# A change to a kernel

A Trainium2 kernel in Tile for eight cores. Each change is traced through the code before it is run; then its result is given, and at the end why.

## The inputs

From the reference program:

~~~python
kernel_name = 'mk_adaln_ffn_d1_seqx_r4_ca6032'
~~~

The reference program's inputs, by name, type and shape, before any split over the cores:

~~~text
x: bfloat16 [8, 512, 256]
cond_256: bfloat16 [8, 64]
L0_cond_q_right: bfloat16 [4, 64]
L0_cond_spectral_gate: bfloat16 [1, 1, 1, 64]
L0_ffn_W_in: bfloat16 [256, 256]
L0_ffn_b_in: bfloat16 [256]
L0_ffn_W_gate: bfloat16 [256, 8]
L0_ffn_b_gate: bfloat16 [8]
L0_ffn_W1: bfloat16 [8, 256, 1024]
L0_ffn_b1: bfloat16 [8, 1024]
L0_ffn_W2: bfloat16 [8, 1024, 256]
L0_ffn_b2: bfloat16 [8, 256]
L0_ffn_W_out: bfloat16 [256, 256]
L0_ffn_b_out: bfloat16 [256]
~~~

## The kernel

This version passes the check below. Lines that stand in the diff are not repeated here, as marked.

~~~python
import concourse.bass as bass
import concourse.tile as tile
from concourse import mybir
BF = mybir.dt.bfloat16
F16 = mybir.dt.float16
F32 = mybir.dt.float32
I32 = mybir.dt.int32
# ... lines 8 to 19 stand in the diff
    return {"x": (("core_a", "core_b", "hbm"), None, None)}
def kernel(tc, ins, outs):
    nc = tc.nc
    out = outs[0]
    ins = {k: v[:] for k, v in ins.items()}
    x = ins["x"]
    V, S, G, PE, SP = nc.vector, nc.scalar, nc.gpsimd, nc.tensor, nc.sync
    with (
        tc.sbuf_pool(name="const", bufs=1) as cp,
        tc.psum_pool(name="acc", bufs=1) as ap,
    ):
        r13 = cp.tile([13, 64], BF, name="r13")
        x_sb = cp.tile([128, 4, 256], BF, name="x_sb")
        win = cp.tile([128, 2, 256], BF, name="win")
        wgate = cp.tile([128, 2, 8], BF, name="wgate")
        rows = cp.tile([1, 520], BF, name="rows")
        binb = cp.tile([128, 256], BF, name="binb")
        b1 = cp.tile([8, 1024], BF, name="b1")
        b2 = cp.tile([8, 256], BF, name="b2")
        wout = cp.tile([128, 2, 256], BF, name="wout")
        SP.dma_start(out=r13[0:8], in_=ins["cond_256"])
        S.dma_start(out=r13[8:12], in_=ins["L0_cond_q_right"])
        SP.dma_start(out=r13[12:13], in_=ins["L0_cond_spectral_gate"].rearrange("a b c d -> (a b c) d"))
        SP.dma_start(out=x_sb[:], in_=x[0].rearrange("(i p) d -> p i d", p=128))
        S.dma_start(out=win[:], in_=ins["L0_ffn_W_in"].rearrange("(k p) c -> p k c", p=128))
        S.dma_start(out=wgate[:], in_=ins["L0_ffn_W_gate"].rearrange("(k p) c -> p k c", p=128))
        S.dma_start(out=rows[:, 0:256], in_=ins["L0_ffn_b_in"].unsqueeze(0))
        S.dma_start(out=rows[:, 256:264], in_=ins["L0_ffn_b_gate"].unsqueeze(0))
        SP.dma_start(out=binb[:], in_=ins["L0_ffn_b_in"].unsqueeze(0).to_broadcast([128, 256]))
        S.dma_start(out=b1[:], in_=ins["L0_ffn_b1"])
        S.dma_start(out=b2[:], in_=ins["L0_ffn_b2"])
        S.dma_start(out=wout[:], in_=ins["L0_ffn_W_out"].rearrange("(k p) c -> p k c", p=128))
        S.dma_start(out=rows[:, 264:520], in_=ins["L0_ffn_b_out"].unsqueeze(0))
        W1 = cp.tile([128, 8 * 2048], BF, name="w1")
        W2 = cp.tile([128, 8 * 2048], BF, name="w2")
        sm = cp.tile([13, 45], BF, name="sm")
        G.memset(sm[:], 0.0)
        for base, row0, table in ((0, 0, LSEL), (16, 8, RSEL)):
            for k, st, step, n, sign in table:
                v = sm[:, base + st : base + st + step * (n - 1) + 1 : step]
                G.affine_select(out=v, in_=v, pattern=[[0, n]], compare_op=ALU.not_equal, fill=float(sign), base=-(row0 + k), channel_multiplier=1)
        G.affine_select(out=sm[:, 32:45], in_=sm[:, 32:45], pattern=[[-1, 13]], compare_op=ALU.not_equal, fill=1.0, base=1, channel_multiplier=1)
        G.affine_select(out=sm[:, 32:33], in_=sm[:, 32:33], pattern=[[0, 1]], compare_op=ALU.not_equal, fill=1.0, base=-12, channel_multiplier=1)
        ident = cp.tile([128, 128], BF, name="ident")
        V.memset(ident[:], 0.0)
        G.affine_select(out=ident[:], in_=ident[:], pattern=[[-1, 128]], compare_op=ALU.not_equal, fill=1.0, base=0, channel_multiplier=1)
        ones = cp.tile([128, 128], BF, name="ones")
        V.memset(ones[:], 1.0)
        half = cp.tile([128, 2], F32, name="half")
        V.memset(half[:], -0.5)
        warm = cp.tile([128, 1], F32, name="warm")
        S.activation(warm[:], half[:, 0:1], ACT.Exp)
        identd = cp.tile([128, 64], BF, name="identd")
# ... lines 73 to 104 stand in the diff
            pq = ps([128, 61], F32, "b0")
            for h in range(2):
                o = pq[64 * h : 64 * h + 64]
                PE.matmul(o[:, 0:8], lhsT=r13[:], rhs=sm[:, 16:32].rearrange("p (k j h) -> p h k j", h=2, j=2)[:, h], start=True, stop=True)
                PE.matmul(o[:, 8:24], lhsT=r13[:], rhs=sm[:, 0:16], start=True, stop=True)
                PE.matmul(o[:, 24:37], lhsT=r13[:], rhs=sm[:, 32:45], start=True, stop=True)
                PE.matmul(o[:, 37:45], lhsT=r13[:], rhs=sm[:, 0:16].rearrange("p (k h j) -> p h k j", h=2, j=4)[:, h], start=True, stop=True)
                PE.matmul(o[:, 45:61], lhsT=r13[:], rhs=sm[:, 16:32], start=True, stop=True)
            cf = cp.tile([128, 61], F32, name="cf")
            V.tensor_copy(cf[:], pq[:])
            sq = cp.tile([128, 12], F32, name="sq")
            ss = cp.tile([128, 2], F32, name="ss")
            V.tensor_mul(sq[:], cf[:, 25:37], cf[:, 25:37])
            prod = cp.tile([128, 2, 2, 4, 4], F32, name="prod")
            V.tensor_mul(
                prod[:, 0],
                cf[:, 8:24].rearrange("p (i k) -> p i k", k=4).unsqueeze(1).to_broadcast([128, 2, 4, 4]),
                cf[:, 0:8].rearrange("p (k j) -> p j k", j=2).unsqueeze(2).to_broadcast([128, 2, 4, 4]),
            )
            V.reduce_sum(ss[:, 0:1], sq[:, 0:8], axis=AX.X)
            V.reduce_sum(ss[:, 1:2], sq[:, 8:12], axis=AX.X)
            V.tensor_mul(
                prod[:, 1],
                cf[:, 37:45].rearrange("p (i k) -> p i k", k=4).unsqueeze(2).to_broadcast([128, 2, 4, 4]),
                cf[:, 45:61].rearrange("p (k j) -> p j k", j=4).unsqueeze(1).to_broadcast([128, 2, 4, 4]),
            )
            V.tensor_scalar_add(ss[:], ss[:], 1e-8)
            rs = cp.tile([128, 2], F32, name="rs")
            G.tensor_tensor(out=rs[:], in0=ss[:], in1=half[:], op=ALU.pow)
            A = cp.tile([128, 16], F32, name="A")
            V.reduce_sum(A[:], prod[:].rearrange("p a b c k -> p (a b c) k"), axis=AX.X)
            scl = cp.tile([128, 1], F32, name="scl")
            V.scalar_tensor_tensor(out=scl[:], in0=rs[:, 0:1], scalar=rs[:, 1:2], in1=cf[:, 24:25], op0=ALU.mult, op1=ALU.mult)
            AA = cp.tile([128, 16], F32, name="AA")
            V.tensor_scalar_mul(AA[:], A[:], scl[:])
            winT = cp.tile([128, 2, 256], BF, name="winT")
            pt = ps([128, 512], BF, "b1")
            for c in range(2):
                for k in range(2):
                    PE.transpose(pt[:, 256 * c + 128 * k : 256 * c + 128 * k + 128], win[:, k, 128 * c : 128 * c + 128], ident[:])
            S.copy(winT[:].rearrange("p a b -> p (a b)"), pt[:])
            xT = cp.tile([128, 2, 512], BF, name="xT")
            for k in range(2):
                pt = ps([128, 512], BF, f"a{k}")
                for i in range(4):
                    PE.transpose(pt[:, 128 * i : 128 * i + 128], x_sb[:, i, 128 * k : 128 * k + 128], ident[:])
                S.copy(xT[:, k, :], pt[:])
            pg = ps([128, 4, 8], F32, "c0")
            for h in range(2):
                for j in range(4):
                    for c in range(2):
                        PE.matmul(pg[64 * h : 64 * h + 64, j, :], lhsT=winT[:, c, 64 * j : 64 * j + 64], rhs=wgate[:, c, :], start=(c == 0), stop=(c == 1))
            wg1 = cp.tile([128, 4, 8], F32, name="wg1")
            S.copy(wg1[:], pg[:])
            pbi = ps([128, 2, 128], F32, "b1")
            for c in range(2):
                PE.matmul(pbi[:, c, :], lhsT=rows[:, 128 * c : 128 * c + 128], rhs=ones[0:1, :], start=True, stop=True)
            binc = cp.tile([128, 2, 128], BF, name="binc")
            S.copy(binc[:], pbi[:])
            plb = ps([128, 8], F32, "c1")
            PE.matmul(plb[:], lhsT=ones[0:1, :], rhs=rows[:, 256:264], start=True, stop=False)
            for c in range(2):
                PE.matmul(plb[:], lhsT=binc[:, c, :], rhs=wgate[:, c, :], start=False, stop=(c == 1))
            lbias = cp.tile([128, 8], F32, name="lbias")
            S.copy(lbias[:], plb[:])
            prw = cp.tile([128, 2, 8, 4], F32, name="prw")
            V.tensor_mul(
                prw[:],
                AA[:, 0:8].rearrange("p (k j) -> p k j", j=4).unsqueeze(2).to_broadcast([128, 2, 8, 4]),
                wg1[:].rearrange("p j e -> p e j").unsqueeze(1).to_broadcast([128, 2, 8, 4]),
            )
            wlf = cp.tile([128, 2, 8], F32, name="wlf")
            V.reduce_sum(wlf[:], prw[:], axis=AX.X)
            wl = cp.tile([128, 2, 2, 8], BF, name="wl")
            V.tensor_copy(wl[:, 0], wlf[:])
            V.tensor_sub(wl[:, 1], wlf[:], wl[:, 0])
            Tb = cp.tile([128, 8, 64], BF, name="Tb")
            for n in range(8):
                if n % 2:
                    S.mul(Tb[:, n, :], identd[:], AA[:, 8 + n : 9 + n])
                else:
                    V.tensor_scalar_mul(Tb[:, n, :], identd[:], AA[:, 8 + n : 9 + n])
            Tbv = Tb[:].rearrange("p (k j) d -> p k (j d)", k=2)
            lg = ps([128, 4, 8], F32, "b0")
            for i in range(4):
                for k in range(2):
                    for q in range(2):
                        PE.matmul(lg[:, i, :], lhsT=xT[:, k, 128 * i : 128 * i + 128], rhs=wl[:, q, k, :], start=(k == 0 and q == 0), stop=(k == 1 and q == 1))
            pw = ps([128, 2, 256], F32, "c0")
            for j in range(2):
                for k in range(2):
                    PE.matmul(pw[:, j, :], lhsT=Tbv[:, k, 128 * j : 128 * j + 128], rhs=win[:, k, :], start=(k == 0), stop=(k == 1))
            weff = cp.tile([128, 2, 256], BF, name="weff")
            S.copy(weff[:], pw[:])
            lgs = cp.tile([128, 4, 8], F32, name="lgs")
            V.tensor_add(lgs[:], lg[:], lbias[:].unsqueeze(1).to_broadcast([128, 4, 8]))
            srt = cp.tile([128, 4, 8], F32, name="srt")
            for i in range(4):
# ... lines 203 to 237 stand in the diff
                for ii in range(2):
                    i = 2 * hf + ii
# ... lines 240 to 298 stand in the diff
            S.activation(ex[:], dl[:], ACT.Exp)
            G.tensor_mul(ex[:], ex[:], mask[:])
            den = cp.tile([128, 4], F32, name="den")
# ... lines 302 to 487 stand in the diff
        every = cp.tile([128, 8, 4, 256], BF, name="every")
        with tc.collective(replica_groups=[list(range(8))], shared_outs=[every[:]], sems=1) as cc:
            (recv,) = cc.sems
            inc = cc.remote_dma_broadcast_einops(
                every[:].rearrange("p r i d -> p r (i d)"), yo[:].rearrange("p i d -> p (i d)"), remote_sem=recv, repeat="R p f -> S p R f"
            )
            cc.wait_inc(recv, inc, acquire=[every[:]])
        for r in range(8):
            SP.dma_start(out=out[r].rearrange("(i p) d -> p i d", p=128), in_=every[:, r])
~~~

## The check

Each version is built for the chip and then run in the instruction-level simulator with its race detector on. The run must end, and the outputs must be finite and agree with the reference within bounds. A version can fail by a data race, a semaphore race, a deadlock, NaN or inf, wrong values, a read of memory that it has not written, or a refusal by the build. The simulator fills memory that was never written with NaN and refuses most reads of bytes that still belong to an earlier tile. Tile gives a tile its slot at its first write; tiles of one tag take their slots in the order in which the code first writes them, while other ready work may be reordered; a deadlock over slots is found when the kernel is built.

## Change 1, to the kernel above

~~~diff
--- before.py
+++ after.py
@@ -8,12 +8,9 @@
 ALU = mybir.AluOpType
 ACT = mybir.ActivationFunctionType
 AX = mybir.AxisListType
-BLK = 64
-NB = 23
-NBP = NB + 1
-NSLOT = NBP * BLK
-NG = NSLOT // 128
-AT = 3
+NG = 8
+CAP = 512
+NROT = 4
 LSEL = [(0, 0, 5, 4, 1), (1, 4, 10, 2, 1), (1, 1, 10, 2, -1), (2, 7, 1, 2, 1), (2, 2, 11, 2, -1), (3, 9, 3, 2, 1), (3, 3, 3, 2, -1)]
 RSEL = [(0, 0, 5, 4, 1), (1, 1, 13, 2, 1), (1, 4, 7, 2, -1), (2, 2, 5, 2, 1), (2, 8, 5, 2, -1), (3, 3, 6, 2, 1), (3, 6, 6, 2, -1)]
 def input_shard_spec():
@@ -73,32 +70,14 @@
         V.tensor_add(identd[:], ident[:, 0:64], ident[:, 64:128])
         tri = cp.tile([128, 128], BF, name="tri")
         G.affine_select(out=tri[:], in_=ones[:], pattern=[[1, 128]], compare_op=ALU.is_gt, fill=0.0, base=0, channel_multiplier=-1)
-        trii = cp.tile([8, 8], BF, name="trii")
-        G.affine_select(out=trii[:], in_=ones[0:8, 0:8], pattern=[[1, 8]], compare_op=ALU.is_ge, fill=0.0, base=0, channel_multiplier=-1)
-        tri64 = cp.tile([8, 8], BF, name="tri64")
-        V.tensor_scalar_mul(tri64[:], tri[0:8, 0:8], float(BLK))
-        thr = cp.tile([8, 7], F32, name="thr")
-        G.iota(thr[:], pattern=[[BLK, 7]], base=BLK, channel_multiplier=0, allow_small_or_imprecise_dtypes=True)
-        iob = cp.tile([8, NBP], F32, name="iob")
-        G.iota(iob[:], pattern=[[1, NBP]], base=0, channel_multiplier=0, allow_small_or_imprecise_dtypes=True)
-        thb = cp.tile([128, NBP], F32, name="thb")
-        G.iota(thb[:], pattern=[[BLK, NBP]], base=BLK, channel_multiplier=0, allow_small_or_imprecise_dtypes=True)
-        ios0 = cp.tile([128, BLK], F16, name="ios0")
-        G.iota(ios0[:], pattern=[[1, BLK]], base=1, channel_multiplier=0, allow_small_or_imprecise_dtypes=True)
-        rw = cp.tile([128, 4, NBP, 2], BF, name="rw")
-        G.iota(rw[:, :, :, 0], pattern=[[0, 4], [0, NBP]], base=0, channel_multiplier=1, allow_small_or_imprecise_dtypes=True)
-        rt = cp.tile([128, 4, 2], BF, name="rt")
-        G.memset(rt[:], 0.0)
-        for i in range(1, 4):
-            G.memset(rt[:, i, 0:1], 128.0 * i)
+        ra = cp.tile([128, 2, 4, 2], F16, name="ra")
+        for k in range(2):
+            G.iota(ra[:, k, :, 0], pattern=[[128, 4]], base=0, channel_multiplier=1, allow_small_or_imprecise_dtypes=True)
+        ios = cp.tile([128, 1024], F16, name="ios")
+        G.iota(ios[:], pattern=[[1, 1024]], base=1, channel_multiplier=0, allow_small_or_imprecise_dtypes=True)
         iot = cp.tile([128, 512], F16, name="iot")
         G.iota(iot[:], pattern=[[1, 512]], base=0, channel_multiplier=0, allow_small_or_imprecise_dtypes=True)
-        ios = cp.tile([128, NBP, BLK], F16, name="ios")
-        G.iota(ios[:].rearrange("p a b -> p (a b)"), pattern=[[1, NSLOT]], base=1, channel_multiplier=0, allow_small_or_imprecise_dtypes=True)
         po = [ap.tile([128, 2, 256], F32, name=f"po{h}") for h in range(2)]
-        sall = cp.tile([128, NG, 4, 2, BLK], BF, name="sall")
-        s0 = sall[:, 0, :, 0, :]
-        xs = [cp.tile([128, 2, BLK], BF, name=f"xs{q}") for q in range(2)]
         with tc.psum_pool(name="ps", bufs=1) as pp:
             def ps(shape, dt, tag):
                 return pp.tile(shape, dt, name=tag, tag=tag)
@@ -203,35 +182,18 @@
                 V.max(out=srt[:, i, :], in_=lgs[:, i, :])
             mask = cp.tile([128, 4, 8], BF, name="mask")
             V.tensor_tensor(mask[:], lgs[:], srt[:, :, 1:2].to_broadcast([128, 4, 8]), op=ALU.is_ge)
-            sp0 = ps([128, 4], F32, "c1")
-            PE.matmul(sp0[:], lhsT=tri[:], rhs=mask[:, :, 0], start=True, stop=False)
-            for j in range(3):
-                PE.matmul(sp0[:, j + 1 : 4], lhsT=ones[:], rhs=mask[:, j : j + 1, 0].to_broadcast([128, 3 - j]), start=False, stop=False)
-            PE.matmul(sp0[:], lhsT=ones[0:1, :], rhs=ones[0:1, 0:4], start=False, stop=True)
             sl_ps = ps([128, 4, 8], F32, "b1")
             PE.matmul(sl_ps[:], lhsT=tri[:], rhs=mask[:], start=True, stop=False)
             for j in range(3):
                 PE.matmul(sl_ps[:, j + 1 : 4, :], lhsT=ones[:], rhs=mask[:, j : j + 1, :].to_broadcast([128, 3 - j, 8]), start=False, stop=False)
-            pc = ps([8, 1], F32, "b0")
+            PE.matmul(sl_ps[:].rearrange("p i e -> p (i e)"), lhsT=ones[0:1, :], rhs=ones[0:1, 0:32], start=False, stop=True)
+            pc = ps([128, 8], F32, "c1")
             for i in range(4):
-                PE.matmul(pc[:], lhsT=mask[:, i, :], rhs=ones[:, 0:1], start=(i == 0), stop=(i == 3))
-            sl0 = cp.tile([128, 4], F16, name="sl0")
-            V.tensor_mul(sl0[:], sp0[:], mask[:, :, 0])
-            junk = cp.tile([8, 7], F32, name="junk")
-            nbf = cp.tile([8, 1], F32, name="nbf")
-            cnt = cp.tile([8, 1], F32, name="cnt")
-            V.tensor_copy(cnt[:], pc[:])
-            V.tensor_tensor(
-                s0, ios0[:].unsqueeze(1).to_broadcast([128, 4, BLK]), sl0[:].unsqueeze(2).to_broadcast([128, 4, BLK]), op=ALU.is_equal
-            )
-            V.tensor_scalar(out=junk[:], in0=thr[:], scalar1=cnt[:], scalar2=1.0, op0=ALU.is_lt, op1=ALU.add, accum_out=nbf[:])
-            nbb = cp.tile([8, 128], BF, name="nbb")
-            V.tensor_copy(nbb[:], nbf[:].to_broadcast([8, 128]))
-            PE.matmul(sl_ps[:], lhsT=nbb[:], rhs=tri64[:].unsqueeze(1).to_broadcast([8, 4, 8]), start=False, stop=True)
-            pend = ps([1, 8], F32, "c1")
-            PE.matmul(pend[:], lhsT=nbb[:, 0:1], rhs=trii[:], start=True, stop=True)
-            pe_ = ps([8, 1], F32, "b0")
-            PE.matmul(pe_[:], lhsT=trii[:], rhs=nbb[:, 0:1], start=True, stop=True)
+                PE.matmul(pc[:], lhsT=ones[:], rhs=mask[:, i, :], start=(i == 0), stop=(i == 3))
+            icnt = cp.tile([1, 8], I32, name="icnt")
+            V.tensor_scalar_max(icnt[:], pc[0:1, :], 1.0)
+            sl = cp.tile([128, 4, 8], F32, name="sl")
+            V.tensor_mul(sl[:], sl_ps[:], mask[:])
             t_sb = cp.tile([128, 4, 256], BF, name="t_sb")
             for hf in range(2):
                 pt2 = ps([128, 2, 256], F32, f"a{hf}")
@@ -240,59 +202,31 @@
                     for k in range(2):
                         PE.matmul(pt2[:, ii, :], lhsT=xT[:, k, 128 * i : 128 * i + 128], rhs=weff[:, k, :], start=(k == 0), stop=(k == 1))
                     V.tensor_add(t_sb[:, i, :], pt2[:, ii, :], binb[:])
-            px0 = ps([128, 2, BLK], F32, "c0")
-            for h in range(2):
-                for i in range(4):
-                    PE.matmul(px0[:, h, :], lhsT=t_sb[:, i, 128 * h : 128 * h + 128], rhs=s0[:, i, :], start=(i == 0), stop=(i == 3))
-            S.copy(xs[0][:], px0[:])
-            sl = cp.tile([128, 4, 8], F32, name="sl")
-            V.scalar_tensor_tensor(out=sl[:], in0=sl_ps[:], scalar=1.0, in1=mask[:], op0=ALU.add, op1=ALU.mult)
-            base = cp.tile([8, 2], F32, name="base")
-            V.tensor_copy(base[:, 1:2], pe_[:])
-            ends = cp.tile([1, 8], F32, name="ends")
-            V.tensor_copy(ends[:], pend[:])
-            s12 = cp.tile([128, 4, 2], F32, name="s12")
-            ssum = cp.tile([128, 4], F32, name="ssum")
-            V.reduce_max(s12[:, :, 0], sl[:], axis=AX.X)
-            V.reduce_sum(ssum[:], sl[:], axis=AX.X)
-            V.tensor_sub(base[:, 0:1], base[:, 1:2], nbf[:])
-            ecmp = cp.tile([1, NBP, 7], F32, name="ecmp")
-            V.tensor_tensor(
-                ecmp[:], iob[0:1, :].unsqueeze(2).to_broadcast([1, NBP, 7]), ends[:, 0:7].unsqueeze(1).to_broadcast([1, NBP, 7]), op=ALU.is_ge
-            )
-            V.tensor_sub(s12[:, :, 1], ssum[:], s12[:, :, 0])
-            shp = [128, NBP, 4]
-            selc = cp.tile(shp, F32, name="selc")
-            seld = cp.tile(shp, F32, name="seld")
-            sel = cp.tile(shp, F16, name="sel")
-            V.tensor_tensor(selc[:], s12[:, :, 0].unsqueeze(1).to_broadcast(shp), thb[:].unsqueeze(2).to_broadcast(shp), op=ALU.is_le)
-            dsl = cp.tile([128, 4], F32, name="dsl")
-            V.tensor_sub(dsl[:], s12[:, :, 0], s12[:, :, 1])
-            eidx = cp.tile([1, NBP], F32, name="eidx")
-            V.reduce_sum(eidx[:], ecmp[:], axis=AX.X)
-            ge = cp.tile([8, NB], F32, name="ge")
-            oh = cp.tile([8, NB], BF, name="oh")
-            V.tensor_scalar(out=ge[:], in0=iob[:, 0:NB], scalar1=base[:, 0:1], scalar2=None, op0=ALU.is_ge)
-            V.tensor_mul(seld[:], selc[:], dsl[:].unsqueeze(1).to_broadcast(shp))
-            V.scalar_tensor_tensor(out=oh[:], in0=iob[:, 0:NB], scalar=base[:, 1:2], in1=ge[:], op0=ALU.is_lt, op1=ALU.mult)
-            eoff = cp.tile([1, NBP], I32, name="eoff")
-            V.tensor_scalar_mul(eoff[:], eidx[:], 2048.0)
-            V.tensor_add(sel[:], seld[:], s12[:, :, 1].unsqueeze(1).to_broadcast(shp))
-            for b in (1, 2):
-                V.tensor_tensor(
-                    sall[:, b // 2, :, b % 2, :], ios[:, b : b + 1, :].to_broadcast([128, 4, BLK]),
-                    sel[:, b, :].unsqueeze(2).to_broadcast([128, 4, BLK]), op=ALU.is_equal,
-                )
-            pb = ps([128, 10, NB], F32, "c1")
-            for t in range(8):
-                PE.matmul(pb[:, t, :], lhsT=b1[:, 128 * t : 128 * t + 128], rhs=oh[:], start=True, stop=True)
-            for c in range(2):
-                PE.matmul(pb[:, 8 + c, :], lhsT=b2[:, 128 * c : 128 * c + 128], rhs=oh[:], start=True, stop=True)
-            bblk = cp.tile([128, 10, NB], F32, name="bblk")
-            S.copy(bblk[:], pb[:])
             for i in range(4):
                 PE.matmul(po[i // 2][:, i % 2, :], lhsT=ident[:], rhs=x_sb[:, i, :], start=(i % 2 == 0), stop=False)
                 PE.matmul(po[i // 2][:, i % 2, :], lhsT=ones[0:1, :], rhs=rows[:, 264:520], start=False, stop=False)
+            pb = ps([128, 10, 8], F32, "c0")
+            for t in range(10):
+                src = b1[:, 128 * t : 128 * t + 128] if t < 8 else b2[:, 128 * t - 1024 : 128 * t - 896]
+                PE.matmul(pb[:, t, :], lhsT=src, rhs=ident[0:8, 0:8], start=True, stop=True)
+            bcol = cp.tile([128, 10, 8], F32, name="bcol")
+            S.copy(bcol[:], pb[:])
+            cnt = cp.tile([128, 8], F32, name="cnt")
+            incl = cp.tile([128, 8], F32, name="incl")
+            base = cp.tile([128, 8], F32, name="base")
+            ibase = cp.tile([1, 8], I32, name="ibase")
+            V.tensor_copy(cnt[:], pc[:])
+            V.tensor_tensor_scan(out=incl[:], data0=cnt[:], data1=cnt[:], initial=0.0, op0=ALU.add, op1=ALU.bypass)
+            V.tensor_sub(base[:], incl[:], cnt[:])
+            V.tensor_scalar_min(ibase[:], base[0:1, :], 1024.0)
+            slg = cp.tile([128, 4, 8], F32, name="slg")
+            V.tensor_mul(slg[:], mask[:], base[:].unsqueeze(1).to_broadcast([128, 4, 8]))
+            V.tensor_add(slg[:], slg[:], sl[:])
+            s12 = cp.tile([128, 2, 4], F32, name="s12")
+            ssum = cp.tile([128, 4], F32, name="ssum")
+            V.reduce_max(s12[:, 0], slg[:], axis=AX.X)
+            V.reduce_sum(ssum[:], slg[:], axis=AX.X)
+            V.tensor_sub(s12[:, 1], ssum[:], s12[:, 0])
             dl = cp.tile([128, 4, 8], F32, name="dl")
             G.tensor_sub(dl[:], lgs[:], srt[:, :, 0:1].to_broadcast([128, 4, 8]))
             ex = cp.tile([128, 4, 8], F32, name="ex")
@@ -302,186 +236,219 @@
             V.reduce_sum(den[:], ex[:], axis=AX.X)
             V.reciprocal(den[:], den[:])
             w1e = cp.tile([128, 4, 8], F32, name="w1e")
-            V.tensor_tensor(w1e[:], sl[:], s12[:, :, 0:1].to_broadcast([128, 4, 8]), op=ALU.is_equal)
+            V.tensor_tensor(w1e[:], slg[:], s12[:, 0].unsqueeze(2).to_broadcast([128, 4, 8]), op=ALU.is_equal)
             V.tensor_mul(w1e[:], w1e[:], ex[:])
             wm = cp.tile([128, 4], F32, name="wm")
             V.reduce_sum(wm[:], w1e[:], axis=AX.X)
-            w12 = cp.tile([128, 3, 4], F32, name="w12")
-            V.tensor_mul(w12[:, 0], wm[:], den[:])
-            V.tensor_scalar(out=w12[:, 1], in0=w12[:, 0], scalar1=-1.0, scalar2=1.0, op0=ALU.mult, op1=ALU.add)
-            V.tensor_sub(w12[:, 2], w12[:, 0], w12[:, 1])
-            wsel = cp.tile(shp, F32, name="wsel")
-            G.tensor_mul(wsel[:], selc[:], w12[:, 2].unsqueeze(1).to_broadcast(shp))
-            G.tensor_add(rw[:, :, :, 1].rearrange("p i b -> p b i"), wsel[:], w12[:, 1].unsqueeze(1).to_broadcast(shp))
-        mids = [cp.tile([128, 8, BLK], BF, name=f"mid{q}") for q in range(2)]
-        eo = cp.tile([128, 2, NSLOT], BF, name="eo")
+            V.tensor_mul(ra[:, 0, :, 1], wm[:], den[:])
+            V.tensor_scalar(out=ra[:, 1, :, 1], in0=ra[:, 0, :, 1], scalar1=-1.0, scalar2=1.0, op0=ALU.mult, op1=ALU.add)
+        se = [cp.tile([128, 4, CAP], BF, name=f"se{q}") for q in range(3)]
+        sab = cp.tile([128, 2, 4, 1024], BF, name="sab")
+        xs = [cp.tile([128, 2, CAP], BF, name=f"xs{q}") for q in range(2)]
+        mids = [cp.tile([128, 8, CAP], BF, name=f"mid{q}") for q in range(2)]
+        eo = cp.tile([128, 2, 1024 + CAP], BF, name="eo")
         Pm = [cp.tile([128, 512], BF, name=f"P{g}") for g in range(NG)]
         ys = [cp.tile([128, 256], BF, name=f"y{g}") for g in range(NG)]
         tkw = cp.tile([128, NG, 2], F32, name="tkw")
-        names = ["sW%d" % e for e in range(8)] + ["sC", "sS", "sX", "sMa", "sMd", "sA", "pA", "pD", "pX", "pE", "sE", "sT", "sP", "pT", "pY", "sY", "pC"]
+        names = [f"sW{j}" for j in range(16)] + ["sS", "sA", "sD", "sE0", "sE1", "pR", "pE", "sQ", "sT", "sP", "pC"]
         sem = {n: tc.alloc_semaphore(n) for n in names}
         with tc.psum_pool(name="ffn", bufs=1) as fp:
-            pma = fp.tile([128, 512], F32, name="pma")
-            pmd_ = fp.tile([128, 512], F32, name="pmd")
-            px = fp.tile([128, 2, 256], F32, name="px")
-            ptk = fp.tile([128, 2, 256], F32, name="ptk")
-            pe2 = fp.tile([128, 2, 256], F32, name="pe2")
-            py = fp.tile([128, 2, 256], F32, name="py")
-            pmd = pmd_[:, 0 : (8 - AT) * BLK].rearrange("p (t s) -> p t s", s=BLK)
+            rot = [fp.tile([128, 512], F32, name=f"rot{q}") for q in range(NROT)]
+            pe2 = [fp.tile([128, 512], F32, name=f"pe{h}") for h in range(2)]
+            prog, uses = [], []
+            def use(kind, a, t, eng):
+                prog.append(("use", len(uses)))
+                uses.append((kind, a, t, eng))
+            for h in range(2):
+                use("X", 0, h, "A")
+            for e in range(8):
+                for t in range(8):
+                    use("M", e, t, "D" if t % 2 else "A")
+                    if t >= 3:
+                        prog.append(("W", e, t - 3))
+                    if t in (4, 5) and e < 7:
+                        use("X", e + 1, t - 4, "A")
+                    if e == 2 and t == 7:
+                        use("T", 0, 0, "D")
+                for t in range(5, 8):
+                    prog.append(("W", e, t))
+            for g in range(NG):
+                use("Y", g, 0, "D" if g % 2 else "A")
+                if g >= 3:
+                    prog.append(("C", g - 3))
+            for g in range(NG - 3, NG):
+                prog.append(("C", g))
+            nth = {"A": 0, "D": 0}
+            order = []
+            for kind, a, t, eng in uses:
+                nth[eng] += 1
+                order.append((eng, nth[eng]))
+            at = {u[:3]: i for i, u in enumerate(uses)}
             done = {
-                (sem["pC"], NG): [W1, W2, eo, *xs, *mids, pma, pmd_, px, ptk, pe2, py, *po, sall, ios, sel, bblk, eoff, t_sb, wout, *ys, *Pm, iot, tkw, rw, rt],
+                (sem["pC"], NG): [W1, W2, eo, *xs, *mids, *rot, *pe2, *po, *se, sab, ios, iot, sl, s12, ra, bcol, icnt, ibase, t_sb, wout, *ys, *Pm, tkw],
             }
-            final = dict(
-                sC=8, sS=NB - 3, sX=NB - 1, sMa=NB, sMd=NB, sA=NB, pA=NB, pD=NB, pX=NB - 1, pE=NB, sE=NB,
-                sT=NG, sP=NG, pT=NG, pY=NG, sY=NG, **{f"sW{e}": 32 for e in range(8)},
-            )
+            final = dict(sS=8, sA=nth["A"], sD=nth["D"], sE0=8, sE1=8, pR=len(uses), pE=8, sQ=8, sT=1, sP=NG, **{f"sW{j}": 16 for j in range(16)})
             for n, v in final.items():
                 done[(sem[n], v)] = []
             with tc.tile_critical(name="ffn", done=done):
                 for e in range(8):
-                    sl_ = slice(2048 * e, 2048 * e + 2048)
-                    SP.dma_start(out=W1[:, sl_].rearrange("p (k c) -> p k c", k=2), in_=ins["L0_ffn_W1"][e].rearrange("(k p) c -> p k c", p=128)).then_inc(sem[f"sW{e}"], 16)
-                    SP.dma_start(out=W2[:, sl_].rearrange("p (k c) -> p k c", k=8), in_=ins["L0_ffn_W2"][e].rearrange("(k p) c -> p k c", p=128)).then_inc(sem[f"sW{e}"], 16)
+                    q = slice(2048 * e, 2048 * e + 2048)
+                    SP.dma_start(out=W1[:, q].rearrange("p (k c) -> p k c", k=2), in_=ins["L0_ffn_W1"][e].rearrange("(k p) c -> p k c", p=128)).then_inc(sem[f"sW{2 * e}"], 16)
+                    SP.dma_start(out=W2[:, q].rearrange("p (k c) -> p k c", k=8), in_=ins["L0_ffn_W2"][e].rearrange("(k p) c -> p k c", p=128)).then_inc(sem[f"sW{2 * e + 1}"], 16)
+                def shape(eng, e):
+                    n = eng.value_load(icnt[0:1, e : e + 1], min_val=1, max_val=CAP)
+                    r = eng.shape_register(e)
+                    eng.move_shape([r], [[(1, n)]])
+                    return r
+                def evac(eng, u, r):
+                    kind, a, t, _ = uses[u]
+                    eng.wait_ge(sem["pR"], u + 1)
+                    inc = sem["sA" if eng is S else "sD"]
+                    b = rot[u % NROT]
+                    if kind == "X":
+                        eng.activation(xs[a % 2][:, t, :].shape_from_register(r), b[:].shape_from_register(r), ACT.Copy).then_inc(inc, 1)
+                    elif kind == "M":
+                        o, i_ = mids[a % 2][:, t, :].shape_from_register(r), b[:].shape_from_register(r)
+                        if eng is S:
+                            eng.activation(o, i_, ACT.Relu, bias=bcol[:, t, a : a + 1]).then_inc(inc, 1)
+                        else:
+                            eng.tensor_scalar(out=o, in0=i_, scalar1=bcol[:, t, a : a + 1], scalar2=0.0, op0=ALU.add, op1=ALU.max).then_inc(inc, 1)
+                    elif kind == "T":
+                        eng.tensor_copy(tkw[:], b[:, 0 : 2 * NG].rearrange("p (g c) -> p g c", c=2)).then_inc(inc, 1)
+                    else:
+                        (eng.copy if eng is S else eng.tensor_copy)(ys[a][:], b[:, 0:256]).then_inc(inc, 1)
+                def evac_e(eng, e, h, r):
+                    o = eng.value_load(ibase[0:1, e : e + 1], min_val=0, max_val=1024)
+                    eng.wait_ge(sem["pE"], e + 1)
+                    dst = eo[:, h, bass.ds(o, CAP)].shape_from_register(r)
+                    src = pe2[h][:].shape_from_register(r)
+                    if eng is S:
+                        ii = eng.activation(dst, src, ACT.Identity, bias=bcol[:, 8 + h, e : e + 1])
+                    else:
+                        ii = eng.tensor_scalar(out=dst, in0=src, scalar1=bcol[:, 8 + h, e : e + 1], scalar2=None, op0=ALU.add)
+                    ii.then_inc(sem[f"sE{h}"], 1)
+                def mine(letter, e):
+                    return [u for u, (kind, a, t, eng) in enumerate(uses) if eng == letter and at_expert[u] == e]
+                at_expert, cur = {}, -1
+                for step in prog:
+                    if step[0] == "use":
+                        kind, a, t, eng = uses[step[1]]
+                        if kind == "M":
+                            cur = a
+                        if kind == "Y":
+                            cur = 8
+                        at_expert[step[1]] = cur
+                ra_ = [None] * 9
+                ra_[0] = shape(S, 0)
+                for u in mine("A", -1):
+                    evac(S, u, ra_[0])
                 for e in range(8):
-                    SP.wait_ge(sem[f"sW{e}"], 32)
-                    SP.sem_inc(sem["sC"], 1)
-                for b in range(3, NB):
+                    if e < 7:
+                        ra_[e + 1] = shape(S, e + 1)
+                    for u in mine("A", e):
+                        evac(S, u, ra_[uses[u][1]])
+                    evac_e(S, e, 0, ra_[e])
+                for u in mine("A", 8):
+                    evac(S, u, None)
+                def make_s(e, r):
+                    if e >= 3:
+                        V.wait_ge(sem["pR"], at[("X", e - 3, 1)] + 1)
                     for i in range(4):
-                        ii = G.tensor_scalar(out=sall[:, b // 2, i, b % 2, :], in0=ios[:, b, :], scalar1=sel[:, b, i : i + 1], scalar2=None, op0=ALU.is_equal)
+                        ii = V.tensor_scalar(
+                            out=se[e % 3][:, i, :].shape_from_register(r), in0=ios[:, 0:CAP].shape_from_register(r),
+                            scalar1=sl[:, i, e : e + 1], scalar2=None, op0=ALU.is_equal,
+                        )
                     ii.then_inc(sem["sS"], 1)
-                def evac_e(b):
-                    V.wait_ge(sem["pE"], b + 1)
-                    V.tensor_tensor(
-                        eo[:, :, BLK * b : BLK * b + BLK], pe2[:, :, 0:BLK], bblk[:, 8:10, b : b + 1].to_broadcast([128, 2, BLK]), op=ALU.add
-                    ).then_inc(sem["sE"], 1)
-                def tok_copy(g):
-                    V.wait_ge(sem["pT"], g + 1)
-                    n = 64 if g < NG - 1 else 0
-                    ii = V.tensor_copy(tkw[0:64, g, :], ptk[0:64, 0, 0:2])
-                    if n:
-                        ii = V.tensor_copy(tkw[64:128, g, :], ptk[64:128, 0, 2:4])
-                    ii.then_inc(sem["sT"], 1)
-                def make_P(g):
-                    V.wait_ge(sem["sT"], g + 1)
-                    n = 128 if g < NG - 1 else 64
+                def make_sab(k, i):
+                    V.tensor_scalar(out=sab[:, k, i, :], in0=ios[:], scalar1=s12[:, k, i : i + 1], scalar2=None, op0=ALU.is_equal).then_inc(sem["sQ"], 1)
+                def make_p(g):
+                    V.wait_ge(sem["sD"], order[at[("T", 0, 0)]][1])
                     V.tensor_scalar(
-                        out=Pm[g][0:n], in0=iot[0:n], scalar1=tkw[0:n, g, 0:1], scalar2=tkw[0:n, g, 1:2], op0=ALU.is_equal, op1=ALU.mult
+                        out=Pm[g][:], in0=iot[:], scalar1=tkw[:, g, 0:1], scalar2=tkw[:, g, 1:2], op0=ALU.is_equal, op1=ALU.mult
                     ).then_inc(sem["sP"], 1)
-                for b in range(NB):
-                    m = mids[b % 2]
-                    V.wait_ge(sem["pD"], b + 1)
-                    V.tensor_tensor(
-                        m[:, AT:8, :], pmd, bblk[:, AT:8, b : b + 1].to_broadcast([128, 8 - AT, BLK]), op=ALU.add
-                    ).then_inc(sem["sA"], 1)
-                    if b % 2 == 0 and b:
-                        tok_copy(b // 2 - 1)
-                    V.wait_ge(sem["sA"], b + 1)
-                    V.tensor_scalar_max(m[:, AT:8, :], m[:, AT:8, :], 0.0).then_inc(sem["sMd"], 1)
-                    if b % 2 == 0 and b:
-                        make_P(b // 2 - 1)
-                    if b:
-                        evac_e(b - 1)
-                tok_copy(NG - 1)
-                make_P(NG - 1)
-                evac_e(NB - 1)
-                def evac_y(g):
-                    n = 128 if g < NG - 1 else 64
-                    S.wait_ge(sem["pY"], g + 1)
-                    S.copy(ys[g][0:n], py[0:n, 0]).then_inc(sem["sY"], 1)
-                def relu(b):
-                    S.wait_ge(sem["pA"], b + 1)
-                    for t in range(AT):
-                        ii = S.activation(mids[b % 2][:, t, :], pma[:, BLK * t : BLK * t + BLK], ACT.Relu, bias=bblk[:, t, b : b + 1])
-                    ii.then_inc(sem["sMa"], 1)
-                def evac_x(b):
-                    S.wait_ge(sem["pX"], b)
-                    S.copy(xs[b % 2][:], px[:, :, 0:BLK]).then_inc(sem["sX"], 1)
-                relu(0)
-                evac_x(1)
-                for b in range(NB):
-                    if b + 1 < NB:
-                        relu(b + 1)
-                    if b + 2 < NB:
-                        evac_x(b + 2)
-                    if b >= 3 and b % 2:
-                        evac_y((b - 3) // 2)
-                evac_y(NG - 2)
-                evac_y(NG - 1)
-                def dispatch(b):
-                    for h in range(2):
+                rd = [None] * 9
+                for e in range(2):
+                    rd[e] = shape(V, e)
+                    make_s(e, rd[e])
+                extra = {0: [(make_sab, 0, i) for i in range(4)], 1: [(make_sab, 1, i) for i in range(4)]}
+                for g in range(NG):
+                    extra.setdefault(3 + g // 2, []).append((make_p, g))
+                for e in range(8):
+                    ex_ = list(extra.get(e, []))
+                    for n, u in enumerate(mine("D", e)):
+                        evac(V, u, rd[uses[u][1]])
+                        if ex_:
+                            f, *args = ex_.pop(0)
+                            f(*args)
+                        if n == 1 and e + 2 < 8:
+                            rd[e + 2] = shape(V, e + 2)
+                            make_s(e + 2, rd[e + 2])
+                    for f, *args in ex_:
+                        f(*args)
+                    evac_e(V, e, 1, rd[e])
+                for u in mine("D", 8):
+                    evac(V, u, None)
+                seen = {"A": 0, "D": 0}
+                def need(u):
+                    eng, n = order[u]
+                    if seen[eng] < n:
+                        seen[eng] = n
+                        PE.wait_ge(sem["sA" if eng == "A" else "sD"], n)
+                rp = [None] * 8
+                rp[0] = shape(PE, 0)
+                for step in prog:
+                    if step[0] == "use":
+                        u = step[1]
+                        kind, a, t, eng = uses[u]
+                        b = rot[u % NROT]
+                        if u >= NROT:
+                            need(u - NROT)
+                        if kind == "X":
+                            if t == 0:
+                                if a:
+                                    rp[a] = shape(PE, a)
+                                PE.wait_ge(sem["sS"], a + 1)
+                            for i in range(4):
+                                mm = PE.matmul(b[:].shape_from_register(rp[a]), lhsT=t_sb[:, i, 128 * t : 128 * t + 128], rhs=se[a % 3][:, i, :].shape_from_register(rp[a]), start=(i == 0), stop=(i == 3))
+                        elif kind == "M":
+                            if t == 0:
+                                PE.wait_ge(sem[f"sW{2 * a}"], 16)
+                                need(at[("X", a, 1)])
+                            for k in range(2):
+                                mm = PE.matmul(b[:].shape_from_register(rp[a]), lhsT=W1[:, 2048 * a + 1024 * k + 128 * t : 2048 * a + 1024 * k + 128 * t + 128], rhs=xs[a % 2][:, k, :].shape_from_register(rp[a]), start=(k == 0), stop=(k == 1))
+                        elif kind == "T":
+                            PE.wait_ge(sem["sQ"], 8)
+                            for g in range(NG):
+                                for i in range(4):
+                                    for k in range(2):
+                                        mm = PE.matmul(b[:, 2 * g : 2 * g + 2], lhsT=sab[:, k, i, 128 * g : 128 * g + 128], rhs=ra[:, k, i, :], start=(i == 0 and k == 0), stop=(i == 3 and k == 1))
+                        else:
+                            if a == 0:
+                                PE.wait_ge(sem["sE0"], 8)
+                                PE.wait_ge(sem["sE1"], 8)
+                            for h in range(2):
+                                mm = PE.matmul(b[:, 0:256], lhsT=eo[:, h, 128 * a : 128 * a + 128], rhs=wout[:, h, :], start=(h == 0), stop=(h == 1))
+                        mm.then_inc(sem["pR"], 1)
+                    elif step[0] == "W":
+                        _, e, t = step
+                        if t == 0:
+                            PE.wait_ge(sem[f"sW{2 * e + 1}"], 16)
+                            if e:
+                                PE.wait_ge(sem["sE0"], e)
+                                PE.wait_ge(sem["sE1"], e)
+                        need(at[("M", e, t)])
+                        for h in range(2):
+                            c = 2048 * e + 256 * t + 128 * h
+                            mm = PE.matmul(pe2[h][:].shape_from_register(rp[e]), lhsT=W2[:, c : c + 128], rhs=mids[e % 2][:, t, :].shape_from_register(rp[e]), start=(t == 0), stop=(t == 7))
+                        if t == 7:
+                            mm.then_inc(sem["pE"], 1)
+                    else:
+                        g = step[1]
+                        PE.wait_ge(sem["sP"], g + 1)
+                        need(at[("Y", g, 0)])
                         for i in range(4):
-                            mm = PE.matmul(px[:, h, 0:BLK], lhsT=t_sb[:, i, 128 * h : 128 * h + 128], rhs=sall[:, b // 2, i, b % 2, :], start=(i == 0), stop=(i == 3))
-                            if h == 0 and i == 0 and b >= 3:
-                                mm._wait_ge(sem["sS"], b - 2)
-                    mm.then_inc(sem["pX"], 1)
-                off = {}
-                def w1(b):
-                    if b:
-                        PE.wait_ge(sem["sMa"], b)
-                    off[b] = r = PE.value_load(eoff[0:1, b : b + 1], min_val=0, max_val=7 * 2048)
-                    PE.wait_ge(sem["sC"], PE.to_reg((r >> 11) + 1))
-                    for t in range(8):
-                        for k in range(2):
-                            mm = PE.matmul(pma[:, BLK * t : BLK * t + BLK] if t < AT else pmd[:, t - AT, :], lhsT=W1[:, bass.ds(r + (1024 * k + 128 * t), 128)], rhs=xs[b % 2][:, k, :], start=(k == 0), stop=(k == 1))
-                            if t == 0 and k == 0 and b:
-                                mm._wait_ge(sem["sX"], b)
-                            if t == AT and k == 0 and b:
-                                mm._wait_ge(sem["sA"], b)
-                        if t == AT - 1:
-                            mm.then_inc(sem["pA"], 1)
-                    mm.then_inc(sem["pD"], 1)
-                def w2(b):
-                    r = off.pop(b)
-                    if b:
-                        PE.wait_ge(sem["sE"], b)
-                    for t in range(8):
-                        for h in range(2):
-                            mm = PE.matmul(pe2[:, h, 0:BLK], lhsT=W2[:, bass.ds(r + (256 * t + 128 * h), 128)], rhs=mids[b % 2][:, t, :], start=(t == 0 and h == 0), stop=(t == 7 and h == 1))
-                            if h == 0 and t in (0, AT):
-                                mm._wait_ge(sem["sMa" if t == 0 else "sMd"], b + 1)
-                    mm.then_inc(sem["pE"], 1)
-                def tokw(g):
-                    if g:
-                        PE.wait_ge(sem["sT"], g)
-                    nb = 2 if g < NG - 1 else 1
-                    for i in range(4):
-                        for part in range(2):
-                            rhs = rt[:, i : i + 1, :].to_broadcast([128, nb, 2]) if part else rw[:, i, 2 * g : 2 * g + nb, :]
-                            mm = PE.matmul(ptk[0 : 64 * nb, 0, 0 : 2 * nb], lhsT=sall[:, g, i, 0:nb, :].rearrange("p b s -> p (b s)"), rhs=rhs, start=(i == 0 and part == 0), stop=(i == 3 and part == 1))
-                    mm.then_inc(sem["pT"], 1)
-                def y(g):
-                    n = 128 if g < NG - 1 else 64
-                    PE.wait_ge(sem["sE"], min(2 * g + 2, NB))
-                    for h in range(2):
-                        mm = PE.matmul(py[0:n, 0, :], lhsT=eo[:, h, 128 * g : 128 * g + n], rhs=wout[:, h, :], start=(h == 0), stop=(h == 1))
-                    mm.then_inc(sem["pY"], 1)
-                def combine(g):
-                    n = 128 if g < NG - 1 else 64
-                    PE.wait_ge(sem["sP"], g + 1)
-                    for i in range(4):
-                        mm = PE.matmul(po[i // 2][:, i % 2, :], lhsT=Pm[g][0:n, 128 * i : 128 * i + 128], rhs=ys[g][0:n, :], start=False, stop=(g == NG - 1 and i % 2 == 1))
-                        if i == 0:
-                            mm._wait_ge(sem["sY"], g + 1)
-                    mm.then_inc(sem["pC"], 1)
-                w1(0)
-                dispatch(1)
-                for b in range(NB):
-                    if b + 1 < NB:
-                        w1(b + 1)
-                    if b + 2 < NB:
-                        dispatch(b + 2)
-                    if b % 2:
-                        tokw(b // 2)
-                    w2(b)
-                    if b >= 3 and b % 2:
-                        y((b - 3) // 2)
-                    if b >= 4 and b % 2 == 0:
-                        combine((b - 4) // 2)
-                tokw(NG - 1)
-                y(NG - 2)
-                combine(NG - 2)
-                y(NG - 1)
-                combine(NG - 1)
+                            mm = PE.matmul(po[i // 2][:, i % 2, :], lhsT=Pm[g][:, 128 * i : 128 * i + 128], rhs=ys[g][:], start=False, stop=(g == NG - 1 and i % 2 == 1))
+                        mm.then_inc(sem["pC"], 1)
         yo = cp.tile([128, 4, 256], BF, name="yo")
         for h in range(2):
             (S.copy if h else V.tensor_copy)(yo[:, 2 * h : 2 * h + 2, :], po[h][:])
~~~

### Trace

1. The diff in order.
- Constants: BLK, NB, NBP, NSLOT and AT go; NG=8, CAP=512 and NROT=4 come.
- Setup: the block iotas, `tri64`, `trii`, `rw`, `rt` and `sall` go; `ra` (F16 [128,2,4,2]) and `ios` (F16 [128,1024]) come.
- Routing: `sp0`, `pend` and `pe_` go; `pc` becomes [128,8] on tag c1, `pb` [128,10,8] moves to c0, and `icnt`, `ibase`, `slg`, `s12` and `bcol` are new.
- Buffers: `se`, `sab`, wider `xs`, `mids` and `eo`.
- PSUM: four `rot` tiles and two `pe2` tiles.
- Semaphores: a new list of 27 and a new `final` dictionary.
- Critical section: rebuilt around `prog`, `uses`, shape registers and `need`.

2. PSUM space. The two `po` tiles take one 2 KiB bank each. Tags b0, b1, a0, a1, c0 and c1 take six in the first phase; four `rot` and two `pe2` take six in the second. Eight banks are used in each phase, so it fits.

3. Tag order. c1 is written by `plb`, then `pc`. c0 is written by `pg`, `pw`, then `pb`; `pw` is drained by `S.copy(weff[:], pw[:])`, printed earlier. b1 is written by the `winT` transposes, `pbi`, `sl_ps`. Each earlier tenant has its reader before the next one, so no cycle appears.

4. Slot numbers. `tri` keeps m > p, an exclusive rank; the matmul of `ones[0:1, :]` with `ones[0:1, 0:32]` adds 1. So `sl` is rank+1 inside the mask and 0 outside. `pc` gives the counts on all partitions, the scan with bypass gives running sums, and `base` is exclusive. `slg` runs 1..1024 over 512 tokens with two experts each. F16 represents integers to 2048 exactly, so `ios`, `iot` and the token index in `ra` are exact.

5. Does every column of `eo` that Y reads get written? Y reads `eo[:, h, 128 * a : 128 * a + 128]`, last columns 896 to 1023. Expert e writes n columns from base e, and the counts add to 1024. An empty expert writes one column, which the next expert, if there is one, overwrites on the same engine; the top start is 1024 and 1024+512=1536 is the width. The region is covered.

6. Rotation, first trips. Uses 0 and 1 are X(0,0) and X(0,1); 2 to 6 are M(0,0) to M(0,4); 7 is X(1,0); 8 is M(0,5). Use 4 writes `rot[0]` after `need(0)`, that is sA ≥ 1, which S increments when the copy of use 0 completes. Each bank is drained before it is refilled, so TensorE and its readers do not share a bank.

7. Can `xs[a % 2]` be overwritten while read? X(e+1) is issued after all M(e-1), and S waits for pR ≥ u+1. The Trainium skill's TensorE page says matmuls complete in program order, so that count covers the M(e-1) reads. `mids[a % 2]` closes likewise: W(e-2,7) precedes M(e,0). `se[e % 3]` is protected by `V.wait_ge(sem["pR"], at[("X", e - 3, 1)] + 1)`.

8. `pe2`. `W(e,0)` waits sE0 ≥ e and sE1 ≥ e, and S and V read after pE ≥ e+1, incremented on the last matmul with h=1. Nothing overlaps.

9. Is there a cycle among the three queues? At e=0 V drains M1, makes sab, drains M3, makes sab and then se for expert 2, drains M5 and M7, then `evac_e`. X(1) needs sS ≥ 2, given before the loop; X(2), during e=1, needs sS ≥ 3, given in e=0. T in e=2 needs sQ ≥ 8: four in e=0, four in e=1. V drains T after M7 and before `evac_e(V, 2, 1)`; TensorE issues T before W(2,5). At the end, Y(0) needs sE0 and sE1 ≥ 8, both posted after W(7,7), and C(g) needs sP ≥ g+1; the extras for e=3 to 6 make two P each, eight in all. The issue orders agree.

10. Do several engines increment one semaphore? sA and sE0 come from S; sD, sE1, sS, sQ and sP from V; pR, pE and pC from TensorE; each sW from one DMA of 16. No count is shared.

11. Final values against increments. `final` lists sS=8 (eight `make_s`), sQ=8, sE0=sE1=8, pE=8, sP=NG=8, pR=len(uses), sA and sD from `nth`, and sW at 16: all match. pC reaches 8. The remaining entry is `sT=1`. Which line increments sT? In the removed code it was `tok_copy`, with `ii.then_inc(sem["sT"], 1)`, and `make_P` waited on it. In the new code the T evacuation is `eng.tensor_copy(tkw[:], ...).then_inc(inc, 1)`, where `inc = sem["sA" if eng is S else "sD"]`, so it posts sD. `make_p` waits on sD also. No line in the new section increments sT.

12. What uses that entry? `done[(sem[n], v)] = []` is passed to `tc.tile_critical(name="ffn", done=done)`. It declares that the section is finished with the tiles listed under it, here none, when sT has reached 1. No tile hangs on the empty list, but an end condition on all declared counts can never be met: sT stays at 0. If completion waits for each pair, whatever follows the section or closes the kernel stalls on every schedule.

13. Other new operands. `sab` BF16 against `ra` F16 are both two-byte matmul operands; the Trainium skill does not say that such a mix is refused. The shape registers on compute engines have their limits unprinted. In bytes per partition, `sab` 16 KiB, `se` 12, `mids` 16, `eo` 6 and the weights 64 leave ample room.

14. Weighing. The rotation, slot and semaphore counts close. The one count that does not is sT, declared as 1 and never raised, and it holds on every schedule. The forecast is a hang at the end of the critical section; the residual doubt is whether an empty-list entry is waited on at all.

Verdict before the run: it deadlocks (chance of passing: 27 in 100).

### Result

The version was refused by the build.

~~~text
ValueError: I-516 (InstActivation): outs[0] has shape_register set, so a simulator would take its shape from a compute shape register. bass and the compiler allow that only on ins[0] and outs[0] of a tensor_copy, tensor_scalar, activation or matmul on the Tensor, Scalar or Vector engine. A custom Vector op takes it on both sources if it runs in pairs, or on out, in0 and in1 if its one output has it, its perf modes are off and it has at most two free dimensions. It is never allowed inside an indirect pattern. With an offset in a register, only a custom op whose output has it takes it. Remove the field from that operand
~~~

## Trying a fix

The message rejects `shape_register` on `outs[0]` of InstActivation I-516. It allows the field on an activation's `outs[0]`, but with an offset in a register only a custom op takes it. `evac_e` combines both: `o` is loaded from `ibase`, and `dst` is `eo[:, h, bass.ds(o, CAP)].shape_from_register(r)`. Change 1 added that line. The `xs` and `mids` outputs have fixed offsets; the V branch of `evac_e` has the same slip.

The offset must stay, so the copy needs the fixed width CAP. The source columns past n then need finite contents: `V.memset` gives them to `pe2` once, before the section. Surplus columns of `eo` start at the next expert's base, whose copy overwrites them. Separately, step 11 found that nothing raises sT, which `final` declares as 1; that entry goes too.

~~~diff
--- before.py
+++ after.py
@@ -251,9 +251,11 @@
         ys = [cp.tile([128, 256], BF, name=f"y{g}") for g in range(NG)]
         tkw = cp.tile([128, NG, 2], F32, name="tkw")
-        names = [f"sW{j}" for j in range(16)] + ["sS", "sA", "sD", "sE0", "sE1", "pR", "pE", "sQ", "sT", "sP", "pC"]
+        names = [f"sW{j}" for j in range(16)] + ["sS", "sA", "sD", "sE0", "sE1", "pR", "pE", "sQ", "sP", "pC"]
         sem = {n: tc.alloc_semaphore(n) for n in names}
         with tc.psum_pool(name="ffn", bufs=1) as fp:
             rot = [fp.tile([128, 512], F32, name=f"rot{q}") for q in range(NROT)]
             pe2 = [fp.tile([128, 512], F32, name=f"pe{h}") for h in range(2)]
+            for h in range(2):
+                V.memset(pe2[h][:], 0.0)
             prog, uses = [], []
             def use(kind, a, t, eng):
@@ -288,5 +290,5 @@
                 (sem["pC"], NG): [W1, W2, eo, *xs, *mids, *rot, *pe2, *po, *se, sab, ios, iot, sl, s12, ra, bcol, icnt, ibase, t_sb, wout, *ys, *Pm, tkw],
             }
-            final = dict(sS=8, sA=nth["A"], sD=nth["D"], sE0=8, sE1=8, pR=len(uses), pE=8, sQ=8, sT=1, sP=NG, **{f"sW{j}": 16 for j in range(16)})
+            final = dict(sS=8, sA=nth["A"], sD=nth["D"], sE0=8, sE1=8, pR=len(uses), pE=8, sQ=8, sP=NG, **{f"sW{j}": 16 for j in range(16)})
             for n, v in final.items():
                 done[(sem[n], v)] = []
@@ -321,6 +323,6 @@
                     o = eng.value_load(ibase[0:1, e : e + 1], min_val=0, max_val=1024)
                     eng.wait_ge(sem["pE"], e + 1)
-                    dst = eo[:, h, bass.ds(o, CAP)].shape_from_register(r)
-                    src = pe2[h][:].shape_from_register(r)
+                    dst = eo[:, h, bass.ds(o, CAP)]
+                    src = pe2[h][:]
                     if eng is S:
                         ii = eng.activation(dst, src, ACT.Identity, bias=bcol[:, 8 + h, e : e + 1])
~~~

Both `eo` writes now carry only a register offset, and the largest range ends at 1024 + 512 = 1536, the width. Overlapping writes by one engine are ordered through sE0 or sE1, TensorE and pE. The memset keeps unwritten columns from being read. Remaining risks are the shape field on a matmul's operands, the F16 and BF16 mix, and any refusal hidden by the first. The closed logic slightly outweighs those. Chance of passing: 62 in 100.

The patched version passed the check.

The pass bears out that the build accepts both `eo` copies at fixed width. It does not test the sT hunk or the memset alone, and the patched version was not run on a chip. The patch cures the fault and keeps the register shapes elsewhere, giving up the count-limited width of the `pe2` evacuation. "whose copy overwrites them" fails for the last expert: its surplus lies at column 1024 and above, unread.

## Why change 1 failed

The rule comes from the build's message: a plain copy or activation operand may take its shape from a register only where its offset is fixed. Before the change the evacuation was `eo[:, :, BLK * b : BLK * b + BLK]`: start and width were both fixed when the kernel was built, and every column of the block was written by the matmuls, so neither a register shape nor prior contents were needed.

On a chip. The build refuses this version, so no program exists and nothing reaches a chip.

The trace in hindsight. Step 13 went wrong. It said "The shape registers on compute engines have their limits unprinted" and passed on, so the new operands were never sorted by how their address is formed. Step 5 used the register start of `eo`, top 1024, but only for coverage and width.

Steps 11 and 12 count correctly that nothing raises sT, though `final` declares `sT=1`. The build stopped with another message, so the effect of that entry was not shown; the patched version deletes sT from `names` and `final`, and no run tested that alone. The forecast of a hang in step 14 rested on an unchecked "If completion waits for each pair", a doubt that the step itself names, and it named the wrong kind of failure.

Step 9 omits the `make_sab` calls after M5 and M7 of expert 0, though its total of four is right. Step 1 calls `eo` wider and `s12` new. The removed `NSLOT` was 24 * 64 = 1536, the same width as `1024 + CAP`, and `s12` existed before with shape [128, 4, 2]. Neither slip bears on the refusal.

To carry over. When a change gives operands shapes from registers, list each one and see whether its address also uses `bass.ds` with a register; by this message a plain activation, tensor_scalar, tensor_copy or matmul may not have both on one operand.
